# A change to a kernel

A Trainium2 kernel in raw Bass. Each change is traced through the code before it is run; then its result is given, and at the end why.

## The inputs

From the reference program:

~~~python
kernel_name = 'mk_seq_preln_d1_jaxref_r8_34f60e'
_drawn_inputs = setup_inputs
def setup_inputs(seed: int=0):
    np.random.seed(seed)
    _w = jnp.asarray
    def _L0_attn_setup():
        import jax, jax.numpy as jnp
        import numpy as np
        EPS = 1e-05
        NUM_HEADS = 16
        FEATURE_DIM = 16
        CHUNK = 64
        def _phi(x):
            f = x.shape[-1]
            return (x[..., :, None] * x[..., None, :]).reshape(*x.shape[:-1], f * f)
        key = jax.random.key(seed)
        ks = jax.random.split(key, 5)
        b, l, d = (4, 256, 128)
        h, f = (NUM_HEADS, FEATURE_DIM)
        hd = d // h
        scale = 0.02
        return {'hidden_states': jax.random.normal(ks[0], (b, l, d), jnp.float32), 'Wq': jax.random.normal(ks[1], (d, h * f), jnp.float32) * scale, 'Wk': jax.random.normal(ks[2], (d, h * f), jnp.float32) * scale, 'Wv': jax.random.normal(ks[3], (d, h * hd), jnp.float32) * scale, 'Wo': jax.random.normal(ks[4], (h * hd, d), jnp.float32) * scale}
    _L0_attn_in = _L0_attn_setup()
    def _L0_ffn_setup():
        import jax, jax.numpy as jnp
        import numpy as np
        B, S, D, E, K = (4, 256, 128, 8, 2)
        H = 4 * D
        key = jax.random.key(seed)
        ks = jax.random.split(key, 4)
        sc = lambda n: 1.0 / np.sqrt(n)
        return {'x': jax.random.normal(ks[0], (B, S, D), jnp.float32), 'gate_w': jax.random.normal(ks[1], (D, E), jnp.float32) * sc(D), 'gate_b': jnp.zeros((E,), jnp.float32), 'w1': jax.random.normal(ks[2], (E, D, H), jnp.float32) * sc(D), 'b1': jnp.zeros((E, H), jnp.float32), 'w2': jax.random.normal(ks[3], (E, H, D), jnp.float32) * sc(H), 'b2': jnp.zeros((E, D), jnp.float32)}
    _L0_ffn_in = _L0_ffn_setup()
    _d = {'L0_attn_hidden_states': _L0_attn_in['hidden_states'], 'L0_attn_Wq': _L0_attn_in['Wq'], 'L0_attn_Wk': _L0_attn_in['Wk'], 'L0_attn_Wv': _L0_attn_in['Wv'], 'L0_attn_Wo': _L0_attn_in['Wo'], 'L0_ffn_gate_w': _L0_ffn_in['gate_w'], 'L0_ffn_gate_b': _L0_ffn_in['gate_b'], 'L0_ffn_w1': _L0_ffn_in['w1'], 'L0_ffn_b1': _L0_ffn_in['b1'], 'L0_ffn_w2': _L0_ffn_in['w2'], 'L0_ffn_b2': _L0_ffn_in['b2']}
    _x0 = _d['L0_attn_hidden_states']
    _d['L0_attn_hidden_states'] = jax.random.normal(jax.random.fold_in(jax.random.key(seed), 1), (16, 256, 128), dtype=_x0.dtype)
    del _x0
    return _d
def setup_inputs(seed=0):
    import zlib
    import numpy as np
    out = dict(_drawn_inputs(seed))
    spreads = {'L0_ffn_gate_b': (0.0, 0.1), 'L0_ffn_b1': (0.0, 0.1), 'L0_ffn_b2': (0.0, 0.1)}
    factors = {}
    for name, (base, spread) in spreads.items():
        noise = np.random.default_rng([zlib.crc32(name.encode()), seed]).standard_normal(out[name].shape)
        drawn = base * np.exp(spread * noise) if base else spread * noise
        out[name] = jnp.asarray(drawn.astype(out[name].dtype))
    for name, factor in factors.items():
        out[name] = (out[name] * factor).astype(out[name].dtype)
    return out
~~~

## The kernel

This version passes the check below. Parts that the changes do not touch are left out, as marked.

~~~python
import numpy as np
import concourse.bass as bass
from concourse import mybir
from contextlib import ExitStack
class Turn:
    def __init__(self, n, lap, slot):
        self.n, self.lap, self.slot = n, lap, slot
def turn(offset, ring, total, lap=None):
    if lap is None:
        return Turn(offset, offset // ring, offset % ring) if 0 <= offset < total else None
    return Turn(lap * ring + offset, lap + offset // ring, offset % ring)
def after(engine, semaphore, count):
    if not (isinstance(count, int) and count <= 0):
        engine.wait_ge(semaphore, count)
def wait_apart(engine, semaphore, count, met):
    if not isinstance(count, int):
        count = engine.to_reg(count)
    engine.wait_ge(*met)
    engine.wait_ge(semaphore, count)
def attention_moe_kernel(nc, x, Wq, Wk, Wv, Wo, gate_w, gate_b, w1, b1, w2, b2, out):
    fp32 = mybir.dt.float32
    bf16 = mybir.dt.bfloat16
    i32 = mybir.dt.int32
    ALU = mybir.AluOpType
    ACT = mybir.ActivationFunctionType
    AX = mybir.AxisListType
    NB, L, D = x.shape
    P = 128
    NTK = L // P
    H, F, HD = 16, 16, 8
    E, _, FF = w1.shape
    FC = FF // P
    TOK = NB * L
    LN_EPS = 1e-5
    ATT_EPS = 1e-5
    TINY = 1e-30
    Q_SCALE = float(F) ** -0.5
    HG = P // F
    NG = H // HG
    PARTS = 3
    K_SLOTS = (0, 0, 0, 1, 1, 2)
    Q_SLOTS = (0, 1, 2, 0, 1, 0)
    SLOTS = len(K_SLOTS)
    KS = SLOTS * F
    GROUPS = 4
    GH = H // GROUPS
    STRIP = 32
    SUB = 16
    REGION = TOK + P
    ROWW = 2 * D + 4
    IDCOL = 2 * D
    NOWHERE = TOK
    TILES = TOK // P + E - 1
    RING = 4
    region = nc.dram_tensor("expert_rows", (E * REGION + P, ROWW), fp32, kind="Internal").ap()
    scratch = nc.dram_tensor("qk_parts", (2, 2, PARTS, H, F, L), bf16, kind="Internal").ap()
    ctx = ExitStack()
    with ctx:
        def sb(name, shape, dt=fp32):
            return ctx.enter_context(nc.sbuf_tensor(name, shape, dt))
        def sem(name):
            return ctx.enter_context(nc.semaphore(name))
# ... lines 63 to 68 left out
        w1_sb = sb("w1_sb", [P, E * FF])
        w2_sb = sb("w2_sb", [P, E * FC * D])
        b1_sb = sb("b1_sb", [P, E * FF])
        b2_sb = sb("b2_sb", [P, E * D])
        ident = sb("ident", [P, P])
        before = sb("before", [P, P], bf16)
# ... lines 75 to 93 left out
        parts = [[sb(f"parts{o}{i}", [P, PARTS, NG * L], bf16) for i in range(2)] for o in range(2)]
        rest = [sb(f"rest{o}", [P, NG * L]) for o in range(2)]
# ... lines 96 to 116 left out
        score = sb("score", [P, NTK, E])
# ... lines 118 to 144 left out
        xr = [sb(f"xr{i}", [P, ROWW]) for i in range(RING)]
        xwT = [sb(f"xwT{i}", [P, P]) for i in range(2)]
        hb = [sb(f"hb{i}", [P, FF]) for i in range(2)]
        hT = [sb(f"hT{i}", [P, FF]) for i in range(2)]
        x2b = [sb(f"x2b{i}", [P, D]) for i in range(2)]
        y_sb = [sb(f"y_sb{i}", [P, D]) for i in range(RING)]
        bank = [ctx.enter_context(nc.psum_tensor(f"bank{i}", [P, 512], fp32)) for i in range(8)]
        score_bank = bank[0:3]
        av_bank = bank[3:5]
# ... lines 154 to 158 left out
        attn_w = sem("attn_w")
        moe_w = sem("moe_w")
# ... lines 161 to 175 left out
        rest_ready = [sem("q_rest"), sem("k_rest")]
        mid_ready = [sem("q_mid"), sem("k_mid")]
        low_ready = [sem("q_low"), sem("k_low")]
        parts_out = [sem(f"parts_out{i}") for i in range(2)]
        stack_in = [sem(f"stack_in{i}") for i in range(2)]
        v_done = sem("v_done")
        v_ready = sem("v_ready")
# ... lines 183 to 189 left out
        o_ready = sem("o_ready")
# ... lines 191 to 200 left out
        x2nT_ready = sem("x2nT_ready")
# ... lines 202 to 216 left out
        xwt_done = sem("xwt_done")
# ... lines 218 to 223 left out
        x2b_ready = sem("x2b_ready")
        y_ready = sem("y_ready")
        y_out = [sem(f"y_out{i}") for i in range(RING)]
        ROUTE_STEPS = 15
        consts = (pool_const, 2)
        ATTN_WEIGHTS = 6 * 16
        MOE_WEIGHTS = 4 * 16
        PERIODS = NB + 4
        LOOP_FROM, LOOP_LAPS = 4, (NB - 6) // 2
        def periods(engine, period):
            def item_at(p, lap=None):
                return lambda lag, total=NB: turn(p - lag, 2, total, lap)
            for p in range(LOOP_FROM):
                period(item_at(p))
            with engine.Fori(0, LOOP_LAPS) as lap:
                for p in range(LOOP_FROM, LOOP_FROM + 2):
                    period(item_at(p, lap))
            for p in range(LOOP_FROM + 2 * LOOP_LAPS, PERIODS):
                period(item_at(p))
        def upto(count):
            return min(count, NB) if isinstance(count, int) else count
        def steps(engine, step):
            def item_at(s, lap=None):
                return lambda lag: turn(s - lag, RING, TILES, lap)
# ... lines 248 to 257 left out
        def _(sp):
# ... lines 259 to 266 left out
            def load_x(b):
                after(sp, xn_ready, b.n - 1)
                sp.dma_start(x_ln[b.slot][:, :, :], x_tiles(b)).then_inc(x_ln_in[b.slot], 16)
            def load_residual(b):
                after(sp, x2_ready, b.n - 1)
                sp.dma_start(x_res[b.slot][:, :, :], x_tiles(b)).then_inc(x_res_in[b.slot], 16)
            def x_tiles(b):
                return x[bass.ds(b.n, 1)].rearrange("a (j p) d -> p (a j) d", p=P)
# ... lines 275 to 281 left out
            for dst, src in ((wq_sb, Wq), (wk_sb, Wk), (wv_sb, Wv), (wo_sb, Wo), (gw_sb, gate_w)):
                if dst is wq_sb:
                    load_x(turn(0, 2, NB))
                sp.dma_start(dst[:, :], src).then_inc(attn_w, 16)
            sp.dma_start(gb_sb[:, :], gate_b.partition_broadcast(P)).then_inc(attn_w, 16)
            load_x(turn(1, 2, NB))
            def period(at):
                if (b := at(1)):
                    load_stacks(b)
                if (b := at(-2)):
                    load_x(b)
                if (b := at(2)):
                    load_residual(b)
                if (b := at(0)):
                    store_parts(b, 0)
                    store_parts(b, 1)
            periods(sp, period)
            sp.wait_ge(counts_ready, 1)
            sp.wait_ge(pool_const, 1)
            for e in range(E):
                n = sp.value_load(count_i[0:1, e:e + 1], min_val=0, max_val=TOK)
                sp.dma_start(region[bass.ds(n + e * REGION, P), :], pad_rows[:, :]).then_inc(pads_in, 16)
            for i in range(2):
                sp.wait_ge(rows_out[i], 16 * NTK * (NB // 2))
            sp.wait_ge(pads_in, 16 * (E + 1))
            sp.wait_ge(table_ready, 1)
            def load_tile(t):
                after(sp, y_out[t.slot], 16 * t.lap)
                at_row = sp.value_load(row_i[0:1, bass.ds(t.n, 1)], min_val=0, max_val=E * REGION)
                sp.dma_start(xr[t.slot][:, :], region[bass.ds(at_row, P), :]).then_inc(xr_in[t.slot], 16)
            with sp.Fori(0, TILES // RING) as lap:
                for s in range(RING):
                    load_tile(turn(s, RING, TILES, lap))
            for s in range(TILES // RING * RING, TILES):
                load_tile(turn(s, RING, TILES))
            for i in range(RING):
                sp.wait_ge(y_out[i], 16 * ((TILES - 1 - i) // RING + 1))
        @block.scalar
        def _(act):
            act.dma_start(w1_sb[:, :].rearrange("p (e n) -> p e n", e=E),
                          w1.rearrange("e d n -> d e n")).then_inc(moe_w, 16)
            act.dma_start(w2_sb[:, :].rearrange("p (e c n) -> p e c n", e=E, c=FC),
                          w2.rearrange("e (c f) n -> f e c n", c=FC)).then_inc(moe_w, 16)
            act.dma_start(b1_sb[:, :], b1.rearrange("e n -> (e n)").partition_broadcast(P)).then_inc(moe_w, 16)
            act.dma_start(b2_sb[:, :], b2.rearrange("e n -> (e n)").partition_broadcast(P)).then_inc(moe_w, 16)
            act.wait_ge(pool_const, 1)
            act.dma_start(region[E * REGION:E * REGION + P, :], pad_rows[:, :]).then_inc(pads_in, 16)
            def square(b, g):
                for k in range(3):
                    act.wait_ge(scored, 12 * b.n + 3 * g + k + 1)
                    if k == 0:
                        after(act, av_done, GROUPS * (b.n - 1) + g + 1)
                    nc.scalar.activation(scores[g][:, k, :, :].rearrange("p h t -> p (h t)"),
                                         score_bank[k][:, :], ACT.Square, scale=Q_SCALE).then_inc(squared, 1)
            def exponent(b):
                act.wait_ge(shifted_ready, b.n + 1)
                after(act, onehot_ready, b.n)
                nc.scalar.activation(expo[:, :, :], shifted[:, :, :], ACT.Exp).then_inc(expo_ready, 1)
            def copy_xnT(b):
                act.wait_ge(tn_done, b.n + 1)
                after(act, v_done, b.n - 1)
                nc.scalar.copy(xnT[b.slot][:, :], p6[:, 0:L]).then_inc(xnT_ready, 1)
            def high(b, o):
                act.wait_ge(proj_done[o], b.n + 1)
                after(act, parts_out[b.slot], 32 * b.lap)
                nc.scalar.copy(parts[o][b.slot][:, 0, :], (p6, p5)[o][:, :]).then_inc(high_ready[o], 1)
            def copy_u(b, g):
                act.wait_ge(av_done, GROUPS * b.n + 2 * g + 2)
                after(act, tu_done, b.n)
                nc.scalar.copy(u_sb[g][:, :], av_bank[g][:, 0:L]).then_inc(u_ready, 1)
            def copy_oT(b):
                act.wait_ge(to_done, b.n + 1)
                after(act, wo_done, b.n)
                nc.scalar.copy(oT[:, :], p7[:, 0:L]).then_inc(oT_ready, 1)
            def copy_x2nT(b):
                act.wait_ge(tx_done, b.n + 1)
                after(act, gate_done, b.n)
                nc.scalar.copy(x2nT[:, :], p6[:, 0:L]).then_inc(x2nT_ready, 1)
            def period(at):
                new, core, tail, route = at(0), at(2), at(3), at(4)
                if core:
                    square(core, 0)
                if route:
                    exponent(route)
                if new:
                    copy_xnT(new)
                if core:
                    square(core, 1)
                if tail:
                    copy_oT(tail)
                if new:
                    high(new, 0)
                if core:
                    square(core, 2)
                    copy_u(core, 0)
                if new:
                    high(new, 1)
                if core:
                    square(core, 3)
                if tail:
                    copy_x2nT(tail)
                if core:
                    copy_u(core, 1)
            periods(act, period)
            def step(at):
                if (t := at(1)):
                    act.wait_ge(ht_done, t.n + 1)
                    after(act, down_done, t.n - 1)
                    nc.scalar.activation(hT[t.slot % 2][:, :], hT_bank[t.slot % 2][:, :],
                                         ACT.Relu).then_inc(hT_ready, 1)
                if (t := at(-1)):
                    copy_xwT(t)
# ... lines 394 to 400 left out
        def _(pool):
# ... lines 402 to 423 left out
            def mask(b, g):
                for k, of in ((0, 1), (2, 3)):
                    wait_apart(pool, squared, 12 * b.n + 3 * g + of, consts)
                    nc.gpsimd.affine_select(out=scores[g][:, k, :, :], in_=scores[g][:, k, :, :],
                                            compare_op=ALU.is_ge, fill=0.0, base=0,
                                            pattern=[[0, GH], [1, P]], channel_multiplier=-1).then_inc(masked, 1)
            def reciprocal_root(b, mv, ve, rstd, stats, var, done):
                wait_apart(pool, stats, b.n + 1, consts)
                nc.gpsimd.tensor_scalar_add(ve[:, :], mv[:, :, 1], LN_EPS).then_inc(var, 1)
                pool.wait_ge(var, b.n + 1)
                nc.gpsimd.tensor_tensor(rstd[:, :], ve[:, :], minus_half[:, :], ALU.pow).then_inc(done, 1)
            def low(b, o):
                pool.wait_ge(mid_ready[o], b.n + 1)
                nc.gpsimd.tensor_tensor(parts[o][b.slot][:, 2, :], rest[o][:, :], parts[o][b.slot][:, 1, :],
                                        ALU.subtract).then_inc(low_ready[o], 1)
            def compare(b):
                pool.wait_ge(logit_ready, b.n + 1)
                after(pool, onehot_ready, b.n)
                for j in range(NTK):
                    last = nc.gpsimd.tensor_tensor(gap[:, j, :, :], logit[:, j, :].unsqueeze(1).broadcast_to([P, E, E]),
                                                   logit[:, j, :].unsqueeze(2).broadcast_to([P, E, E]), ALU.subtract)
                last.then_inc(gap_ready, 1)
            def scatter(b):
                wait_apart(pool, row_ready, b.n + 1, consts)
                for j in range(NTK):
                    nc.gpsimd.indirect_dma_start(
                        out=region, out_offset=bass.IndirectOffsetOnAxis(ap=slot_i[b.slot][:, j:j + 1], axis=0),
                        in_=row[b.slot][:, j, :], in_offset=None).then_inc(rows_out[b.slot], 16)
            def norm1(b):
                reciprocal_root(b, mv1, ve1, rstd1, ln1_stats, ln1_var, ln1_rstd)
            norm1(turn(0, 2, NB))
            def period(at):
                new, core, tail, route, ahead_ = at(0), at(2), at(3), at(4), at(-1)
                if core:
                    mask(core, 0)
                if route:
                    compare(route)
                if core:
                    mask(core, 1)
                if new:
                    low(new, 0)
                if core:
                    mask(core, 2)
                if tail:
                    reciprocal_root(tail, mv2, ve2, rstd2, ln2_stats, ln2_var, ln2_rstd)
                if new:
                    low(new, 1)
                if core:
                    mask(core, 3)
                if ahead_:
                    norm1(ahead_)
                if route:
                    scatter(route)
            periods(pool, period)
            pool.wait_ge(moe_w, MOE_WEIGHTS)
            pool.wait_ge(table_ready, 1)
            def add_bias(t):
                e = pool.value_load(expert_i[0:1, bass.ds(t.n, 1)], min_val=0, max_val=E - 1)
                pool.wait_ge(xr_in[t.slot], 16 * (t.lap + 1))
                after(pool, y_ready, t.n - 1)
                nc.gpsimd.tensor_tensor(x2b[t.slot % 2][:, :], xr[t.slot][:, D:2 * D],
                                        b2_sb[:, bass.ds(e * D, D)], ALU.add).then_inc(x2b_ready, 1)
            def scatter_out(t):
                wait_apart(pool, y_ready, t.n + 1, consts)
                nc.gpsimd.indirect_dma_start(
                    out=out.rearrange("b l d -> (b l) d"),
                    out_offset=bass.IndirectOffsetOnAxis(ap=xr[t.slot][:, IDCOL:IDCOL + 1].bitcast(i32), axis=0),
                    in_=y_sb[t.slot][:, :], in_offset=None,
                    bounds_check=TOK - 1, oob_is_err=False).then_inc(y_out[t.slot], 16)
            def step(at):
                if (t := at(0)):
                    add_bias(t)
                if (t := at(2)):
                    scatter_out(t)
            steps(pool, step)
        @block.vector
        def _(dve):
# ... lines 501 to 516 left out
            def norm1_stats(b):
                dve.wait_ge(x_ln_in[b.slot], 16 * (b.lap + 1))
                norm_stats(b, x_ln[b.slot], stats1, mv1, ln1_step, ln1_stats)
            def norm1_apply(b):
                dve.wait_ge(ln1_rstd, b.n + 1)
                after(dve, tn_done, b.n)
                for j in range(NTK):
                    ins = nc.vector.tensor_scalar(xn[:, j, :], x_ln[b.slot][:, j, :], mv1[:, j, 0:1],
                                                  rstd1[:, j:j + 1], ALU.subtract, ALU.mult)
                ins.then_inc(xn_ready, 1)
            def split(b, o):
                dve.wait_ge(high_ready[o], b.n + 1)
                after(dve, low_ready[o], b.n)
                nc.vector.tensor_tensor(rest[o][:, :], (p6, p5)[o][:, :], parts[o][b.slot][:, 0, :],
                                        ALU.subtract).then_inc(rest_ready[o], 1)
                dve.wait_ge(rest_ready[o], b.n + 1)
                nc.vector.tensor_copy(parts[o][b.slot][:, 1, :], rest[o][:, :]).then_inc(mid_ready[o], 1)
            def place_v(b):
                dve.wait_ge(v_done, b.n + 1)
                after(dve, av_done, GROUPS * (b.n - 1))
                for r in range(2):
                    ins = nc.vector.tensor_copy(
                        v_ext[b.slot][:, :, r, :, SUB * r:SUB * r + HD],
                        p5[:, 0:NTK * H * HD].rearrange("p (j x r d) -> p j x r d", j=NTK, r=2, d=HD)[:, :, :, r, :])
                ins.then_inc(v_ready, 1)
            def divide(b):
                dve.wait_ge(tu_done, b.n + 1)
                heads = p5[:, :].rearrange("p (j h w) -> p j h w", h=HG, w=SUB)
                nc.vector.tensor_scalar_add(den[:, :, :], heads[:, :, :, HD], ATT_EPS).then_inc(den_step, 1)
                dve.wait_ge(den_step, 2 * b.n + 1)
                nc.vector.reciprocal(rden[:, :, :], den[:, :, :]).then_inc(den_step, 1)
                dve.wait_ge(den_step, 2 * b.n + 2)
                after(dve, to_done, b.n)
                nc.vector.tensor_tensor(o_sb[:, :, :, :].rearrange("p j g (h d) -> p (j g) h d", d=HD),
                                        heads[:, :, :, 0:HD],
                                        rden[:, :, :].unsqueeze(3).broadcast_to([P, NG * NTK, HG, HD]),
                                        ALU.mult).then_inc(o_ready, 1)
# ... lines 554 to 562 left out
            def norm2_apply(b):
                dve.wait_ge(ln2_rstd, b.n + 1)
                after(dve, tx_done, b.n - 1)
                for j in range(NTK):
                    ins = nc.vector.tensor_scalar(x2n[b.slot][:, j, :], row[b.slot][:, j, D:2 * D],
                                                  mv2[:, j, 0:1], rstd2[:, j:j + 1], ALU.subtract, ALU.mult)
                ins.then_inc(x2n_ready, 1)
            def wide(ap):
                return ap.unsqueeze(2).broadcast_to([P, NTK, E])
            def shared(ap):
                return ap.unsqueeze(1).broadcast_to([P, NTK, E])
# ... lines 574 to 582 left out
            def route_choice(b):
                def stepped(k, ins):
                    ins.then_inc(route_step, 1)
                    dve.wait_ge(route_step, ROUTE_STEPS * b.n + k)
                dve.wait_ge(expo_ready, b.n + 1)
                stepped(2, nc.vector.reduce_sum(esum[:, :], expo[:, :, :], AX.X))
                stepped(3, nc.vector.reciprocal(rsum[:, :], esum[:, :]))
                stepped(4, nc.vector.tensor_tensor(score[:, :, :], expo[:, :, :], wide(rsum[:, :]), ALU.mult))
                stepped(5, nc.vector.scalar_tensor_tensor(out=key0[:, :, :], in0=score[:, :, :], scalar=0.0,
                                                          in1=shared(number1[:, :]), op0=ALU.is_gt, op1=ALU.mult))
                dve.wait_ge(gap_ready, b.n + 1)
                stepped(6, nc.vector.tensor_tensor(ahead[:, :, :, :], gap[:, :, :, :],
                                                   ties[:, :, :].unsqueeze(1).broadcast_to([P, NTK, E, E]),
                                                   ALU.is_ge))
                stepped(7, nc.vector.reduce_sum(rank[:, :, :], ahead[:, :, :, :], AX.X))
                stepped(8, nc.vector.scalar_tensor_tensor(out=key[:, :, :], in0=rank[:, :, :], scalar=1.5,
                                                          in1=key0[:, :, :], op0=ALU.is_lt, op1=ALU.mult))
                stepped(9, nc.vector.reduce_max(chosen[:, :], key[:, :, :], AX.X))
                after(dve, prefix_done, b.n)
                nc.vector.tensor_tensor(onehot[:, :, :], key[:, :, :], wide(chosen[:, :]),
                                        ALU.is_equal).then_inc(onehot_ready, 1)
                dve.wait_ge(onehot_ready, b.n + 1)
                stepped(10, nc.vector.tensor_tensor(picked[:, :, :], onehot[:, :, :], score[:, :, :], ALU.mult))
                stepped(11, nc.vector.reduce_sum(weight[:, :], picked[:, :, :], AX.X))
                for j in range(NTK):
                    nc.vector.tensor_scalar(row[b.slot][:, j, 0:D], x2n[b.slot][:, j, :], weight[:, j:j + 1], None,
                                            ALU.mult)
                nc.vector.tensor_copy(row[b.slot][:, :, IDCOL].bitcast(i32), token[:, :])
                stepped(12, nc.vector.tensor_scalar_add(token[:, :], token[:, :], float(L)))
            def route_place(b):
                dve.wait_ge(prefix_done, b.n + 1)
                nc.vector.tensor_tensor(place[:, :, :], p7[:, 0:NTK * E].rearrange("p (j e) -> p j e", j=NTK),
                                        shared(base[:, :]), ALU.add).then_inc(route_step, 1)
                dve.wait_ge(route_step, ROUTE_STEPS * b.n + 13)
                nc.vector.tensor_tensor(base[:, :], base[:, :], p7[:, NTK * E:(NTK + 1) * E],
                                        ALU.add).then_inc(prefix_read, 1)
                nc.vector.tensor_tensor(placed[:, :, :], onehot[:, :, :], place[:, :, :],
                                        ALU.mult).then_inc(route_step, 1)
                dve.wait_ge(route_step, ROUTE_STEPS * b.n + 14)
                nc.vector.reduce_sum(nth[:, :], placed[:, :, :], AX.X).then_inc(route_step, 1)
                dve.wait_ge(route_step, ROUTE_STEPS * b.n + 15)
                nc.vector.scalar_tensor_tensor(out=slot_i[b.slot][:, :], in0=chosen[:, :], scalar=float(REGION),
                                               in1=nth[:, :], op0=ALU.mult, op1=ALU.add).then_inc(row_ready, 1)
            norm1_stats(turn(0, 2, NB))
            norm1_apply(turn(0, 2, NB))
            dve.wait_ge(attn_w, ATTN_WEIGHTS)
            def period(at):
                new, vb, tail, route, ahead_ = at(0), at(1), at(3), at(4), at(-1)
                if route:
                    route_logits(route)
                if tail:
                    divide(tail)
                if route:
                    route_choice(route)
                if new:
                    split(new, 0)
                if tail:
                    residual(tail)
                if new:
                    split(new, 1)
                if tail:
                    norm2_apply(tail)
                if vb:
                    place_v(vb)
                if ahead_:
                    norm1_stats(ahead_)
                if route:
                    route_place(route)
                if ahead_:
                    norm1_apply(ahead_)
            periods(dve, period)
            ts = [0]
            def stepped(ins):
                ts[0] += 1
                ins.then_inc(table_step, 1)
                dve.wait_ge(table_step, ts[0])
# ... lines 659 to 685 left out
            def step(at):
                if (t := at(0)):
                    dve.wait_ge(up_done, t.n + 1)
                    after(dve, ht_done, t.n - 1)
                    e = dve.value_load(expert_i[0:1, bass.ds(t.n, 1)], min_val=0, max_val=E - 1)
                    nc.vector.tensor_tensor(hb[t.slot % 2][:, :], up_bank[t.slot % 2][:, :],
                                            b1_sb[:, bass.ds(e * FF, FF)], ALU.add).then_inc(hb_ready, 1)
                if (t := at(2)):
                    dve.wait_ge(down_done, t.n + 1)
                    dve.wait_ge(x2b_ready, t.n + 1)
                    after(dve, y_out[t.slot], 16 * t.lap)
                    nc.vector.tensor_tensor(y_sb[t.slot][:, :], down_bank[t.slot % 2][:, 0:D],
                                            x2b[t.slot % 2][:, :], ALU.add).then_inc(y_ready, 1)
            steps(dve, step)
        @block.tensor
        def _(pe):
            def mm(o, l, r, start=True, stop=True):
                return nc.tensor.matmul(o, lhsT=l, rhs=r, start=start, stop=stop)
            def transpose(o, i):
                return nc.tensor.transpose(o, i, ident[:, :])
            def score(b, g):
                if g == 0:
                    pe.wait_ge(stack_in[b.slot], 16 * 2 * SLOTS * (b.lap + 1))
                qs, ks = stack[0][b.slot], stack[1][b.slot]
                for k, (kt, qt) in enumerate(((0, 0), (0, 1), (1, 1))):
                    after(pe, squared, 12 * b.n + 3 * (g - 1) + k + 1)
                    for c in range(GH):
                        h = HG * (g // 2) + 2 * c + g % 2
                        last = mm(score_bank[k][:, c * P:(c + 1) * P], ks[:, h, kt * P:(kt + 1) * P],
                                  qs[:, h, qt * P:(qt + 1) * P])
                    last.then_inc(scored, 1)
            def weigh(b, g):
                gg, r = g // 2, g % 2
                pe.wait_ge(masked, 8 * b.n + 2 * g + 2)
                if g == 0:
                    pe.wait_ge(v_ready, b.n + 1)
                if r == 0:
                    after(pe, u_ready, 2 * (b.n - 1) + gg + 1)
                v = v_ext[b.slot]
                for c in range(GH):
                    mm(av_bank[gg][STRIP * c:STRIP * (c + 1), 0:L], v[:, 0, r, GH * gg + c, :],
                       scores[g][:, 0:2, c, :], start=r == 0, stop=False)
                for c in range(GH):
                    last = mm(av_bank[gg][STRIP * c:STRIP * (c + 1), P:L], v[:, 1, r, GH * gg + c, :],
                              scores[g][:, 2, c, :], start=False, stop=r == 1)
                last.then_inc(av_done, 1)
            def transpose_u(b, vb):
                pe.wait_ge(u_ready, 2 * b.n + 2)
                after(pe, v_ready, upto(b.n + 2))
                for g in range(NG):
                    for j in range(NTK):
                        c = j * NG + g
                        last = transpose(p5[:, c * P:(c + 1) * P], u_sb[g][:, j * P:(j + 1) * P])
                last.then_inc(tu_done, 1)
            def transpose_xn(b):
                pe.wait_ge(xn_ready, b.n + 1)
                after(pe, x2nT_ready, b.n - 3)
                for j in range(NTK):
                    last = transpose(p6[:, j * P:(j + 1) * P], xn[:, j, :])
                last.then_inc(tn_done, 1)
            def project(b, o):
                pe.wait_ge(xnT_ready, b.n + 1)
                if o == 1:
                    after(pe, o_ready, b.n - 2)
                for g in range(NG):
                    last = mm((p6, p5)[o][:, g * L:(g + 1) * L], (wq_sb, wk_sb)[o][:, g * P:(g + 1) * P],
                              xnT[b.slot][:, :])
                last.then_inc(proj_done[o], 1)
            def project_v(b):
                after(pe, rest_ready[1], upto(b.n + 2))
                for j in range(NTK):
                    last = mm(p5[:, j * P:(j + 1) * P], xnT[b.slot][:, j * P:(j + 1) * P], wv_sb[:, :])
                last.then_inc(v_done, 1)
            def transpose_o(b):
                pe.wait_ge(o_ready, b.n + 1)
                after(pe, logit_ready, b.n)
                for j in range(NTK):
                    last = transpose(p7[:, j * P:(j + 1) * P], o_sb[:, j, :, :].rearrange("p g n -> p (g n)"))
                last.then_inc(to_done, 1)
            def project_o(b):
                pe.wait_ge(oT_ready, b.n + 1)
                for j in range(NTK):
                    last = mm(p7[:, j * P:(j + 1) * P], oT[:, j * P:(j + 1) * P], wo_sb[:, :])
                last.then_inc(wo_done, 1)
            def transpose_x2n(b):
                pe.wait_ge(x2n_ready, b.n + 1)
                after(pe, rest_ready[0], upto(b.n + 4))
                for j in range(NTK):
                    last = transpose(p6[:, j * P:(j + 1) * P], x2n[b.slot][:, j, :])
                last.then_inc(tx_done, 1)
            def gate(b):
                pe.wait_ge(x2nT_ready, b.n + 1)
                after(pe, prefix_read, b.n)
                for j in range(NTK):
                    last = mm(p7[:, j * E:(j + 1) * E], x2nT[:, j * P:(j + 1) * P], gw_sb[:, :])
                last.then_inc(gate_done, 1)
            def prefix(b):
                pe.wait_ge(onehot_ready, b.n + 1)
                after(pe, x2_ready, upto(b.n + 2))
                mm(p7[:, 0:E], before[:, :], onehot[:, 0, :])
                mm(p7[:, E:2 * E], before[:, :], onehot[:, 1, :], stop=False)
                mm(p7[:, E:2 * E], ones[:, :], onehot[:, 0, :], start=False)
                mm(p7[:, 2 * E:3 * E], ones[:, :], onehot[:, 0, :], stop=False)
                mm(p7[:, 2 * E:3 * E], ones[:, :], onehot[:, 1, :], start=False).then_inc(prefix_done, 1)
            pe.wait_ge(pool_const, 2)
            pe.wait_ge(attn_w, ATTN_WEIGHTS)
            def period(at):
                new, vb, core, tail, route = at(0), at(1), at(2), at(3), at(4)
                if core:
                    score(core, 0)
                if tail:
                    transpose_u(tail, vb)
                if new:
                    transpose_xn(new)
                if core:
                    score(core, 1)
                    weigh(core, 0)
                if tail:
                    transpose_o(tail)
                if new:
                    project(new, 0)
                if core:
                    score(core, 2)
                    weigh(core, 1)
                if tail:
                    project_o(tail)
                if new:
                    project(new, 1)
                if core:
                    score(core, 3)
                    weigh(core, 2)
                if tail:
                    transpose_x2n(tail)
                if vb:
                    project_v(vb)
                if route:
                    prefix(route)
                if core:
                    weigh(core, 3)
                if tail:
                    gate(tail)
            periods(pe, period)
            pe.wait_ge(moe_w, MOE_WEIGHTS)
            pe.wait_ge(table_ready, 1)
            def transpose_xw(t):
                pe.wait_ge(xr_in[t.slot], 16 * (t.lap + 1))
                after(pe, xwT_ready, t.n)
                transpose(xw_bank[:, 0:P], xr[t.slot][:, 0:D]).then_inc(xwt_done, 1)
            def go_up(t):
                e = pe.value_load(expert_i[0:1, bass.ds(t.n, 1)], min_val=0, max_val=E - 1)
# ... lines 836 to 853 left out
            def step(at):
                if (t := at(0)):
                    go_up(t)
                if (t := at(1)):
                    transpose_h(t)
                if (t := at(2)):
                    go_down(t)
                if (t := at(-1)):
                    transpose_xw(t)
            transpose_xw(turn(0, RING, TILES))
            steps(pe, step)
_INS = ['L0_attn_hidden_states', 'L0_attn_Wq', 'L0_attn_Wk', 'L0_attn_Wv', 'L0_attn_Wo', 'L0_ffn_gate_w',
        'L0_ffn_gate_b', 'L0_ffn_w1', 'L0_ffn_b1', 'L0_ffn_w2', 'L0_ffn_b2']
def kernel(**inputs):
# ... lines 868 to 873 left out
    for name in _INS:
        a = _np.ascontiguousarray(inputs[name])
        arrays[f"in_{name}"] = a
        args.append(nc.dram_tensor(f"in_{name}", a.shape, _mybir.dt.from_np(a.dtype), kind="ExternalInput").ap())
    shape = inputs[_INS[0]].shape
    args.append(nc.dram_tensor("out_0", shape, _mybir.dt.float32, kind="ExternalOutput").ap())
# ... lines 880 to 883 left out
~~~

## The check

Each version is built for the chip and then run in the instruction-level simulator with its race detector on. The run must end, and the outputs must be finite and agree with the reference within bounds. A version can fail by a data race, a semaphore race, a deadlock, NaN or inf, wrong values, a read of memory that it has not written, or a refusal by the build. The simulator fills memory that was never written with NaN and refuses most reads of bytes that still belong to an earlier tile.

## Change 1, to the kernel above

~~~diff
--- before.py
+++ after.py
@@ -147,6 +147,7 @@
         hb = [sb(f"hb{i}", [P, FF]) for i in range(2)]
         hT = [sb(f"hT{i}", [P, FF]) for i in range(2)]
         x2b = [sb(f"x2b{i}", [P, D]) for i in range(2)]
+        token_of = [sb(f"token_of{i}", [P, 1], i32) for i in range(RING)]
         y_sb = [sb(f"y_sb{i}", [P, D]) for i in range(RING)]
         bank = [ctx.enter_context(nc.psum_tensor(f"bank{i}", [P, 512], fp32)) for i in range(8)]
         score_bank = bank[0:3]
@@ -228,12 +229,12 @@
         consts = (pool_const, 2)
         ATTN_WEIGHTS = 6 * 16
         MOE_WEIGHTS = 4 * 16
-        PERIODS = NB + 4
-        LOOP_FROM, LOOP_LAPS = 4, (NB - 6) // 2
+        PERIODS = NB + 5
+        LOOP_FROM, LOOP_LAPS = 5, (NB - 7) // 2
         def periods(engine, period):
             def item_at(p, lap=None):
                 return lambda lag, total=NB: turn(p - lag, 2, total, lap)
-            for p in range(LOOP_FROM):
+            for p in range(-1, LOOP_FROM):
                 period(item_at(p))
             with engine.Fori(0, LOOP_LAPS) as lap:
                 for p in range(LOOP_FROM, LOOP_FROM + 2):
@@ -284,13 +285,12 @@
                     load_x(turn(0, 2, NB))
                 sp.dma_start(dst[:, :], src).then_inc(attn_w, 16)
             sp.dma_start(gb_sb[:, :], gate_b.partition_broadcast(P)).then_inc(attn_w, 16)
-            load_x(turn(1, 2, NB))
             def period(at):
                 if (b := at(1)):
                     load_stacks(b)
                 if (b := at(-2)):
                     load_x(b)
-                if (b := at(2)):
+                if (b := at(3)):
                     load_residual(b)
                 if (b := at(0)):
                     store_parts(b, 0)
@@ -306,11 +306,14 @@
             sp.wait_ge(pads_in, 16 * (E + 1))
             sp.wait_ge(table_ready, 1)
             def load_tile(t):
-                after(sp, y_out[t.slot], 16 * t.lap)
+                after(sp, xwt_done, t.n - RING + 1)
+                after(sp, x2b_ready, t.n - RING + 1)
                 at_row = sp.value_load(row_i[0:1, bass.ds(t.n, 1)], min_val=0, max_val=E * REGION)
                 sp.dma_start(xr[t.slot][:, :], region[bass.ds(at_row, P), :]).then_inc(xr_in[t.slot], 16)
-            with sp.Fori(0, TILES // RING) as lap:
-                for s in range(RING):
+            for s in range(RING):
+                load_tile(turn(s, RING, TILES))
+            with sp.Fori(0, TILES // RING - 1) as lap:
+                for s in range(RING, 2 * RING):
                     load_tile(turn(s, RING, TILES, lap))
             for s in range(TILES // RING * RING, TILES):
                 load_tile(turn(s, RING, TILES))
@@ -318,14 +321,21 @@
                 sp.wait_ge(y_out[i], 16 * ((TILES - 1 - i) // RING + 1))
         @block.scalar
         def _(act):
-            act.dma_start(w1_sb[:, :].rearrange("p (e n) -> p e n", e=E),
-                          w1.rearrange("e d n -> d e n")).then_inc(moe_w, 16)
-            act.dma_start(w2_sb[:, :].rearrange("p (e c n) -> p e c n", e=E, c=FC),
-                          w2.rearrange("e (c f) n -> f e c n", c=FC)).then_inc(moe_w, 16)
-            act.dma_start(b1_sb[:, :], b1.rearrange("e n -> (e n)").partition_broadcast(P)).then_inc(moe_w, 16)
-            act.dma_start(b2_sb[:, :], b2.rearrange("e n -> (e n)").partition_broadcast(P)).then_inc(moe_w, 16)
             act.wait_ge(pool_const, 1)
             act.dma_start(region[E * REGION:E * REGION + P, :], pad_rows[:, :]).then_inc(pads_in, 16)
+            def load_experts(p):
+                if p == 1:
+                    act.dma_start(w1_sb[:, :].rearrange("p (e n) -> p e n", e=E),
+                                  w1.rearrange("e d n -> d e n")).then_inc(moe_w, 16)
+                if p == 2:
+                    act.dma_start(w2_sb[:, :].rearrange("p (e c n) -> p e c n", e=E, c=FC),
+                                  w2.rearrange("e (c f) n -> f e c n", c=FC)).then_inc(moe_w, 16)
+                if p == 3:
+                    act.dma_start(b1_sb[:, :], b1.rearrange("e n -> (e n)").partition_broadcast(P)
+                                  ).then_inc(moe_w, 16)
+                if p == 4:
+                    act.dma_start(b2_sb[:, :], b2.rearrange("e n -> (e n)").partition_broadcast(P)
+                                  ).then_inc(moe_w, 16)
             def square(b, g):
                 for k in range(3):
                     act.wait_ge(scored, 12 * b.n + 3 * g + k + 1)
@@ -345,6 +355,9 @@
                 act.wait_ge(proj_done[o], b.n + 1)
                 after(act, parts_out[b.slot], 32 * b.lap)
                 nc.scalar.copy(parts[o][b.slot][:, 0, :], (p6, p5)[o][:, :]).then_inc(high_ready[o], 1)
+            def middle(b, o):
+                act.wait_ge(rest_ready[o], b.n + 1)
+                nc.scalar.copy(parts[o][b.slot][:, 1, :], rest[o][:, :]).then_inc(mid_ready[o], 1)
             def copy_u(b, g):
                 act.wait_ge(av_done, GROUPS * b.n + 2 * g + 2)
                 after(act, tu_done, b.n)
@@ -358,30 +371,36 @@
                 after(act, gate_done, b.n)
                 nc.scalar.copy(x2nT[:, :], p6[:, 0:L]).then_inc(x2nT_ready, 1)
             def period(at):
-                new, core, tail, route = at(0), at(2), at(3), at(4)
+                new, core, late, tail, route, nxt = at(0), at(2), at(3), at(4), at(5), at(-1)
                 if core:
                     square(core, 0)
+                if new:
+                    high(new, 0)
                 if route:
                     exponent(route)
+                if core:
+                    square(core, 1)
                 if new:
-                    copy_xnT(new)
-                if core:
-                    square(core, 1)
-                if tail:
-                    copy_oT(tail)
+                    middle(new, 0)
+                    high(new, 1)
+                if late:
+                    copy_u(late, 1)
+                if core:
+                    square(core, 2)
                 if new:
-                    high(new, 0)
-                if core:
-                    square(core, 2)
-                    copy_u(core, 0)
-                if new:
-                    high(new, 1)
-                if core:
-                    square(core, 3)
+                    middle(new, 1)
                 if tail:
                     copy_x2nT(tail)
                 if core:
-                    copy_u(core, 1)
+                    square(core, 3)
+                if nxt:
+                    copy_xnT(nxt)
+                if late:
+                    copy_oT(late)
+                if core:
+                    copy_u(core, 0)
+                if new and isinstance(new.n, int):
+                    load_experts(new.n)
             periods(act, period)
             def step(at):
                 if (t := at(1)):
@@ -432,10 +451,6 @@
                 nc.gpsimd.tensor_scalar_add(ve[:, :], mv[:, :, 1], LN_EPS).then_inc(var, 1)
                 pool.wait_ge(var, b.n + 1)
                 nc.gpsimd.tensor_tensor(rstd[:, :], ve[:, :], minus_half[:, :], ALU.pow).then_inc(done, 1)
-            def low(b, o):
-                pool.wait_ge(mid_ready[o], b.n + 1)
-                nc.gpsimd.tensor_tensor(parts[o][b.slot][:, 2, :], rest[o][:, :], parts[o][b.slot][:, 1, :],
-                                        ALU.subtract).then_inc(low_ready[o], 1)
             def compare(b):
                 pool.wait_ge(logit_ready, b.n + 1)
                 after(pool, onehot_ready, b.n)
@@ -451,29 +466,23 @@
                         in_=row[b.slot][:, j, :], in_offset=None).then_inc(rows_out[b.slot], 16)
             def norm1(b):
                 reciprocal_root(b, mv1, ve1, rstd1, ln1_stats, ln1_var, ln1_rstd)
-            norm1(turn(0, 2, NB))
             def period(at):
-                new, core, tail, route, ahead_ = at(0), at(2), at(3), at(4), at(-1)
+                core, tail, route, nxt = at(2), at(4), at(5), at(-1)
                 if core:
                     mask(core, 0)
                 if route:
                     compare(route)
-                if core:
-                    mask(core, 1)
-                if new:
-                    low(new, 0)
-                if core:
-                    mask(core, 2)
                 if tail:
                     reciprocal_root(tail, mv2, ve2, rstd2, ln2_stats, ln2_var, ln2_rstd)
-                if new:
-                    low(new, 1)
-                if core:
-                    mask(core, 3)
-                if ahead_:
-                    norm1(ahead_)
+                if nxt:
+                    norm1(nxt)
+                if core:
+                    mask(core, 1)
+                    mask(core, 2)
                 if route:
                     scatter(route)
+                if core:
+                    mask(core, 3)
             periods(pool, period)
             pool.wait_ge(moe_w, MOE_WEIGHTS)
             pool.wait_ge(table_ready, 1)
@@ -482,12 +491,16 @@
                 pool.wait_ge(xr_in[t.slot], 16 * (t.lap + 1))
                 after(pool, y_ready, t.n - 1)
                 nc.gpsimd.tensor_tensor(x2b[t.slot % 2][:, :], xr[t.slot][:, D:2 * D],
-                                        b2_sb[:, bass.ds(e * D, D)], ALU.add).then_inc(x2b_ready, 1)
+                                        b2_sb[:, bass.ds(e * D, D)], ALU.add)
+                if not isinstance(t.lap, int) or t.lap:
+                    wait_apart(pool, y_out[t.slot], 16 * t.lap, consts)
+                nc.gpsimd.tensor_copy(token_of[t.slot][:, :],
+                                      xr[t.slot][:, IDCOL:IDCOL + 1].bitcast(i32)).then_inc(x2b_ready, 1)
             def scatter_out(t):
                 wait_apart(pool, y_ready, t.n + 1, consts)
                 nc.gpsimd.indirect_dma_start(
                     out=out.rearrange("b l d -> (b l) d"),
-                    out_offset=bass.IndirectOffsetOnAxis(ap=xr[t.slot][:, IDCOL:IDCOL + 1].bitcast(i32), axis=0),
+                    out_offset=bass.IndirectOffsetOnAxis(ap=token_of[t.slot][:, 0:1], axis=0),
                     in_=y_sb[t.slot][:, :], in_offset=None,
                     bounds_check=TOK - 1, oob_is_err=False).then_inc(y_out[t.slot], 16)
             def step(at):
@@ -526,11 +539,12 @@
                 ins.then_inc(xn_ready, 1)
             def split(b, o):
                 dve.wait_ge(high_ready[o], b.n + 1)
-                after(dve, low_ready[o], b.n)
                 nc.vector.tensor_tensor(rest[o][:, :], (p6, p5)[o][:, :], parts[o][b.slot][:, 0, :],
                                         ALU.subtract).then_inc(rest_ready[o], 1)
-                dve.wait_ge(rest_ready[o], b.n + 1)
-                nc.vector.tensor_copy(parts[o][b.slot][:, 1, :], rest[o][:, :]).then_inc(mid_ready[o], 1)
+            def low(b, o):
+                dve.wait_ge(mid_ready[o], b.n + 1)
+                nc.vector.tensor_tensor(parts[o][b.slot][:, 2, :], rest[o][:, :], parts[o][b.slot][:, 1, :],
+                                        ALU.subtract).then_inc(low_ready[o], 1)
             def place_v(b):
                 dve.wait_ge(v_done, b.n + 1)
                 after(dve, av_done, GROUPS * (b.n - 1))
@@ -623,33 +637,34 @@
                 dve.wait_ge(route_step, ROUTE_STEPS * b.n + 15)
                 nc.vector.scalar_tensor_tensor(out=slot_i[b.slot][:, :], in0=chosen[:, :], scalar=float(REGION),
                                                in1=nth[:, :], op0=ALU.mult, op1=ALU.add).then_inc(row_ready, 1)
-            norm1_stats(turn(0, 2, NB))
-            norm1_apply(turn(0, 2, NB))
-            dve.wait_ge(attn_w, ATTN_WEIGHTS)
             def period(at):
-                new, vb, tail, route, ahead_ = at(0), at(1), at(3), at(4), at(-1)
+                new, vb, late, tail, route, nxt = at(0), at(1), at(3), at(4), at(5), at(-1)
                 if route:
                     route_logits(route)
-                if tail:
-                    divide(tail)
-                if route:
-                    route_choice(route)
                 if new:
                     split(new, 0)
                 if tail:
                     residual(tail)
+                if nxt:
+                    norm1_stats(nxt)
+                if route:
+                    route_choice(route)
+                if new:
+                    low(new, 0)
+                if tail:
+                    norm2_apply(tail)
                 if new:
                     split(new, 1)
-                if tail:
-                    norm2_apply(tail)
+                if nxt:
+                    norm1_apply(nxt)
+                if new:
+                    low(new, 1)
+                if late:
+                    divide(late)
+                if route:
+                    route_place(route)
                 if vb:
                     place_v(vb)
-                if ahead_:
-                    norm1_stats(ahead_)
-                if route:
-                    route_place(route)
-                if ahead_:
-                    norm1_apply(ahead_)
             periods(dve, period)
             ts = [0]
             def stepped(ins):
@@ -729,8 +744,9 @@
                     last = mm(av_bank[gg][STRIP * c:STRIP * (c + 1), P:L], v[:, 1, r, GH * gg + c, :],
                               scores[g][:, 2, c, :], start=False, stop=r == 1)
                 last.then_inc(av_done, 1)
-            def transpose_u(b, vb):
+            def transpose_u(b):
                 pe.wait_ge(u_ready, 2 * b.n + 2)
+                after(pe, rest_ready[1], upto(b.n + 4))
                 after(pe, v_ready, upto(b.n + 2))
                 for g in range(NG):
                     for j in range(NTK):
@@ -739,19 +755,21 @@
                 last.then_inc(tu_done, 1)
             def transpose_xn(b):
                 pe.wait_ge(xn_ready, b.n + 1)
-                after(pe, x2nT_ready, b.n - 3)
+                after(pe, x2nT_ready, b.n - 4)
+                after(pe, rest_ready[0], b.n)
                 for j in range(NTK):
                     last = transpose(p6[:, j * P:(j + 1) * P], xn[:, j, :])
                 last.then_inc(tn_done, 1)
             def project(b, o):
                 pe.wait_ge(xnT_ready, b.n + 1)
                 if o == 1:
-                    after(pe, o_ready, b.n - 2)
+                    after(pe, v_ready, b.n - 1)
                 for g in range(NG):
                     last = mm((p6, p5)[o][:, g * L:(g + 1) * L], (wq_sb, wk_sb)[o][:, g * P:(g + 1) * P],
                               xnT[b.slot][:, :])
                 last.then_inc(proj_done[o], 1)
             def project_v(b):
+                after(pe, o_ready, b.n - 1)
                 after(pe, rest_ready[1], upto(b.n + 2))
                 for j in range(NTK):
                     last = mm(p5[:, j * P:(j + 1) * P], xnT[b.slot][:, j * P:(j + 1) * P], wv_sb[:, :])
@@ -769,7 +787,7 @@
                 last.then_inc(wo_done, 1)
             def transpose_x2n(b):
                 pe.wait_ge(x2n_ready, b.n + 1)
-                after(pe, rest_ready[0], upto(b.n + 4))
+                after(pe, rest_ready[0], upto(b.n + 5))
                 for j in range(NTK):
                     last = transpose(p6[:, j * P:(j + 1) * P], x2n[b.slot][:, j, :])
                 last.then_inc(tx_done, 1)
@@ -790,40 +808,41 @@
             pe.wait_ge(pool_const, 2)
             pe.wait_ge(attn_w, ATTN_WEIGHTS)
             def period(at):
-                new, vb, core, tail, route = at(0), at(1), at(2), at(3), at(4)
+                new, vb, core, late, tail, route, nxt = at(0), at(1), at(2), at(3), at(4), at(5), at(-1)
                 if core:
                     score(core, 0)
-                if tail:
-                    transpose_u(tail, vb)
-                if new:
-                    transpose_xn(new)
-                if core:
-                    score(core, 1)
-                    weigh(core, 0)
-                if tail:
-                    transpose_o(tail)
-                if new:
-                    project(new, 0)
-                if core:
-                    score(core, 2)
-                    weigh(core, 1)
+                if late:
+                    weigh(late, 2)
                 if tail:
                     project_o(tail)
                 if new:
+                    project(new, 0)
+                if core:
+                    score(core, 1)
+                if late:
+                    weigh(late, 3)
+                if new:
                     project(new, 1)
                 if core:
-                    score(core, 3)
-                    weigh(core, 2)
+                    score(core, 2)
+                    weigh(core, 0)
+                if late:
+                    transpose_u(late)
                 if tail:
                     transpose_x2n(tail)
+                if route:
+                    prefix(route)
+                if core:
+                    score(core, 3)
+                    weigh(core, 1)
+                if tail:
+                    gate(tail)
                 if vb:
                     project_v(vb)
-                if route:
-                    prefix(route)
-                if core:
-                    weigh(core, 3)
-                if tail:
-                    gate(tail)
+                if nxt:
+                    transpose_xn(nxt)
+                if late:
+                    transpose_o(late)
             periods(pe, period)
             pe.wait_ge(moe_w, MOE_WEIGHTS)
             pe.wait_ge(table_ready, 1)
~~~

### Trace

1. The hunks, in order.
- `token_of`: four [P,1] int32 SBUF tensors are added.
- `PERIODS` goes 20→21 and `LOOP_FROM` 4→5, `LOOP_LAPS` is (16-7)//2=4, and periods start at -1.
- SP: `load_x(1)` moves to period -1, `load_residual` goes from lag 2 to 3, and `load_tile` waits on `xwt_done`/`x2b_ready` with four peeled tiles.
- ACT: expert loads move to periods 1..4, `middle` is added, and the period is reordered with `late`=p-3, `tail`=p-4, `route`=p-5, `nxt`=p+1.
- Pool: `low` is removed, masks are reordered, and the token copy is added to `add_bias`; the scatter uses `token_of`.
- DVE: `low` arrives, the second-part copy leaves, the order changes, and the `attn_w` wait goes.
- PE: p5/p6 guards change, and `weigh` 2 and 3 run one period late.

2. Loop arithmetic. The static periods are -1..4, the loop covers 5..12, and the static tail is 13..20. At p=5, `route` has offset 0. At p=12, `load_x` takes b=14, below 16. `upto` is unclipped in the loop: the largest is `tail.n+5`=8+5=13. At p=20, `route`=15, so every batch ends. The new [P,1] tensors are a few bytes per partition.

3. Start. In period -1 `at(-2)` gives b=1, and batch 0 was loaded between the weights. DVE runs `norm1_stats(0)`, Pool `norm1(0)`, DVE `norm1_apply(0)`, PE `transpose_xn(0)`, ACT `copy_xnT(0)`. Each has its own wait. Then `project(0,0)` waits `xnT_ready`>=1. This chain closes.

4. Does DVE read `gb_sb` before it lands, now that `dve.wait_ge(attn_w, ...)` is gone? The body of `route_logits` is left out, but logits come from `gate`, on PE, which passed `attn_w`>=96 before all periods. The first printed effect is at p=5. Ordering follows through `gate_done` if `route_logits` waits for the matmul it reads; that line is not changed.

5. Bank p5. PE order per period is `project(new,1)`, `transpose_u(late)`, `project_v(vb)`.
- `project(b,1)` waits `v_ready`>=b-1, which is `place_v(b-2)`, the last p5 reader of period b-1.
- At p=1 that count is 0 and is skipped. Can `project(1,1)` overwrite p5 while `split(0,1)` reads? `project(1,0)` waited `xnT_ready`>=2. `copy_xnT(1)` runs on ACT after `middle(0,1)`, which waits `rest_ready[1]`>=1. Closed.
- `transpose_u(b)` waits `rest_ready[1]`>=b+4, exactly `split(new,1)`, and that one waited `high_ready[1]`.
- `project_v(b)` waits `o_ready`>=b-1, which is `divide(b-2)`, the `late` of that period.
- p=18: does `transpose_u(15)` overwrite what `divide(14)` reads? Both guards are clipped to 16 and long met, but `transpose_o(14)` at the end of p=17 waits `o_ready`>=15. Closed.

6. Bank p6. The order is `project(new,0)`, `transpose_x2n(tail)`, `transpose_xn(nxt)`. The first waits `xnT_ready`, the second `rest_ready[0]`>=b+5, the third `x2nT_ready`>=b-4 (nxt=b, tail=b-5) and `rest_ready[0]`>=b. At p=17, with no projection, `gate(12)` at p=16 had waited `x2nT_ready`>=13.

7. Bank p7. The order is `project_o(tail)`, `prefix(route)`, `gate(tail)`, `transpose_o(late)`.
- `prefix(b)` waits `x2_ready`>=b+2, which is `residual(b+1)`, the tail.
- `gate(b)` waits `prefix_read`>=b, the route.
- `transpose_o(b)` waits `logit_ready`>=b, which is `route_logits(b-1)`, and DVE reaches that one only in the next period. Is this a cycle? For DVE to finish the period it needs `tu_done`, `prefix_done`, `v_done` (all earlier on PE), `mid_ready` and `expo_ready` (before `copy_oT` on ACT), and Pool's `norm1`, `reciprocal_root` and `compare`. None needs `transpose_o(b)`. DVE advances, and `gate(b-1)` is done, so PE is released. At p=18 the wait of 15 is met by `route_logits(14)` at p=19. No cycle.
- `prefix(15)` at p=20 waits `onehot_ready`>=16, after the logits were read.

8. Attention banks. `av_done` order is weigh(b,0), (b,1), then next period (b,2), (b,3), before (b+1,0): count 4b+g+1 holds. `u_ready` order is copy_u(b,0), then copy_u(b,1), then copy_u(b+1,0): 2b+g+1 holds. `weigh(late,2)` waits 2(b-1)+2, satisfied one period earlier. `square(b,2)` waits for weigh(b-1,2), early in the same PE period. `place_v(b)` waits 4(b-1), which is weigh(b-2,3), before its v_ext slot is rewritten.

9. A middle period for deadlock, p=8. PE passes score(6,0), weigh(5,2), project_o(4), project(8,0), score(6,1), weigh(5,3), project(8,1), score(6,2), weigh(6,0). ACT's `copy_u(5,1)` needs weigh(5,3), already issued. `transpose_u(5)` needs `split(8,1)`. DVE reaches it after `route_choice(3)` (exponent and compare early), `low(8,0)` (ACT `middle(8,0)`, which follows square(6,1) and waits for `split(8,0)`) and `norm2_apply(4)` (Pool before mask 1). `gate(4)` needs `route_place(3)`, which follows `low(8,1)` and `divide(5)`. ACT's `middle(8,1)` precedes `copy_x2nT`. Then `project_v(7)`, `transpose_xn(9)` and `copy_xnT(9)` with `v_done`>=8 follow. Pool's scatter follows `route_place(3)`, and its mask 3 is needed only next period. No cycle is found.

10. `rest` and `parts`. May `split(b)` overwrite `rest[o]` while ACT still reads b-1? DVE's `low(b-1,o)` waited `mid_ready[o]`>=b. `low` itself sees the rest write through ACT's `rest_ready` wait, then `mid_ready`. `high` waits `parts_out`, and `middle` and `low` come after it. These operands are SBUF and legal on both engines.

11. Expert loads. n=1..4 are all static periods, so four increments of 16 make 64. PE and Pool wait only for the full 64, so partial completions are harmless. PE holds that wait before its step loop; `b1_sb` on DVE follows `up_done`. The left-out `go_up` lines remain unseen.

12. `load_tile`, 39 tiles: 0..3, then 8 laps giving 4..35, then 36..38. Tile 4 waits `xwt_done`>=1 and `x2b_ready`>=1. Printed readers of `xr` are `transpose_xw`, the bias add and the token copy. Does `x2b_ready` on the copy cover the add? Both are Pool instructions, and each Q7 core finishes its share of the add before the copy. The Trainium skill says completion needs the reads and writes of all eight cores, with writes landed; the two touch unrelated outputs.

13. `token_of[slot]` is rewritten only after `y_out[slot]`>=16*lap, so the previous scatter DMA has completed. That scatter was issued two Pool steps before (tile t-4 at step t-2), so no self-block. Tokens reach 4096, exact even through fp32. The scatter waits `y_ready`, which follows `x2b_ready`, so the token copy is complete before the indices are read.

14. `load_residual(b)` at period b+3 precedes `residual(b)` at b+4 and waits `residual(b-2)` from b+2. `x2n` and `row` slots of tail and route differ by one, so they alternate. The wait on `rows_out` would be in left-out `residual`; the scatter of b-2 runs at b+3, still before it.

15. Weighing. The riskiest access is `project(1,1)` on p5 with its guard skipped, closed by `middle`'s `act.wait_ge(rest_ready[o], b.n + 1)` ahead of `copy_xnT(1)`. The next is the cross-period wait of `transpose_o`, which has no cycle. The residual risk lies in unseen lines and the long ordering chains. The forecast is a pass.

Verdict before the run: it passes the check (chance of passing: 85 in 100).

### Result

The version passed the check.

## Why change 1 passed

A near version failed with a data race:

~~~text
PsumBankConflict: PSUM bank conflict (core 0): Activation READ(bank5) and the earlier PE WRITE(bank5) both use PSUM bank 5, partitions 0-31, and nothing orders them: the earlier instruction is PE instruction #14 and engine Activation is only synchronized with PE instructions through #12.
Prior Instruction I-3610 :  PE Matmult out=[dt.float32@bank5_set+128:[[512, 128], [1, 128]]] in=[dt.float32@wv_sb_set:[[128, 128], [1, 128]], dt.float32@xnT0_set+128:[[256, 128], [1, 128]]] start_tensor_calc=True stop_tensor_calc=True tile_size=(128, 128) tile_position=(0, 0)  update:S[v_done]++1
[cut]
~~~

From that version to this one:

~~~diff
--- before.py
+++ after.py
@@ -311,6 +311,8 @@
                 at_row = sp.value_load(row_i[0:1, bass.ds(t.n, 1)], min_val=0, max_val=E * REGION)
                 sp.dma_start(xr[t.slot][:, :], region[bass.ds(at_row, P), :]).then_inc(xr_in[t.slot], 16)
-            with sp.Fori(0, TILES // RING) as lap:
-                for s in range(RING):
+            for s in range(RING):
+                load_tile(turn(s, RING, TILES))
+            with sp.Fori(0, TILES // RING - 1) as lap:
+                for s in range(RING, 2 * RING):
                     load_tile(turn(s, RING, TILES, lap))
             for s in range(TILES // RING * RING, TILES):
@@ -491,5 +493,6 @@
                 nc.gpsimd.tensor_tensor(x2b[t.slot % 2][:, :], xr[t.slot][:, D:2 * D],
                                         b2_sb[:, bass.ds(e * D, D)], ALU.add)
-                after(pool, y_out[t.slot], 16 * t.lap)
+                if not isinstance(t.lap, int) or t.lap:
+                    wait_apart(pool, y_out[t.slot], 16 * t.lap, consts)
                 nc.gpsimd.tensor_copy(token_of[t.slot][:, :],
                                       xr[t.slot][:, IDCOL:IDCOL + 1].bitcast(i32)).then_inc(x2b_ready, 1)
@@ -745,4 +748,5 @@
                 pe.wait_ge(u_ready, 2 * b.n + 2)
                 after(pe, rest_ready[1], upto(b.n + 4))
+                after(pe, v_ready, upto(b.n + 2))
                 for g in range(NG):
                     for j in range(NTK):
@@ -753,4 +757,5 @@
                 pe.wait_ge(xn_ready, b.n + 1)
                 after(pe, x2nT_ready, b.n - 4)
+                after(pe, rest_ready[0], b.n)
                 for j in range(NTK):
                     last = transpose(p6[:, j * P:(j + 1) * P], xn[:, j, :])
@@ -766,4 +771,5 @@
             def project_v(b):
                 after(pe, o_ready, b.n - 1)
+                after(pe, rest_ready[1], upto(b.n + 2))
                 for j in range(NTK):
                     last = mm(p5[:, j * P:(j + 1) * P], xnT[b.slot][:, j * P:(j + 1) * P], wv_sb[:, :])
~~~

The easiest place to break is `p5`, bank 5 in the message, between the key projection and the value projection. In period 1 no `core` or `late` work stands on PE between `project(1, 1)` and `project_v(0)`. ACT's `high(1, 1)` waits only for `proj_done[1]` >= 2, which orders it after the first but not against the second. The guard `after(pe, o_ready, b.n - 1)` is skipped there, since its count is -1.

The line that holds is `after(pe, rest_ready[1], upto(b.n + 2))` in `project_v`. For batch 0 it waits for 2, the increment of `split(1, 1)`. That split itself waited for `high_ready[1]` >= 2, so both readers of the key projection are finished.

The near version lacks this line. Its message names a PE matmul from `xnT0_set+128` with `wv_sb_set` that updates `v_done`, against an ACT read of bank 5. That is `project_v` on an even batch against `high(..., 1)`; likely batch 0 in period 1, since the batch is not printed. Besides the bank conflict, the value projection would replace key data not yet copied.

The deciding rule comes from the message, two engines on one bank with nothing ordering them, and the Trainium skill's PSUM page agrees by bank and quadrant.

On a chip. No chip run of this version is shown, and a pass in the simulator leaves that open.

The trace in hindsight. The forecast was right. Step 5 decided most of it: its account of `project(1,1)`, `transpose_u` and the `o_ready` count holds. For `project_v(b)`, though, it gave only `o_ready`>=b-1 and never named the `rest_ready[1]` wait, the one whose loss made the near version fail; the closing step ranked `project(1,1)` riskiest instead.

Step 3 is false in "loaded between the weights": `load_x(turn(0, 2, NB))` is issued before `wq_sb`, the first weight in that loop. Nothing depended on it.

The logits wait in step 4 and the `rows_out` wait in step 14 rest on left-out lines; the pass settles both for the simulator, along with the cycle question of steps 7 and 9.

To carry over. When projections that share a PSUM bank are reordered on PE, list every reader of the previous contents on each other engine and name the wait that covers it before each overwrite, working the first periods where other guards have counts of zero or less.
